# A change to a kernel

A Trainium2 kernel in raw Bass. Each change is traced through the code before it is run; then its result is given, and at the end why.

## The inputs

From the reference program:

~~~python
kernel_name = 'mk_xattn_ffn_d4_seqx_r4_22c72f'
~~~

The reference program's inputs, by name, type and shape:

~~~text
x: float32 [8, 256, 256]
ctx_768: float32 [8, 256, 192]
mask_BxS2_bf1: bool [8, 256]
L0_xattn_Wq: float32 [256, 256]
L0_xattn_Wk: float32 [192, 256]
L0_xattn_Wv: float32 [192, 256]
L0_xattn_Wo: float32 [256, 256]
L0_ffn_Wr: float32 [256, 8]
L0_ffn_W1: float32 [8, 256, 1024]
L0_ffn_W2: float32 [8, 1024, 256]
L1_xattn_Wv: float32 [128, 256]
L1_xattn_bv: float32 [128]
L1_xattn_Wt: float32 [128, 192]
L1_xattn_bt: float32 [128]
L1_ffn_wqkv: float32 [2, 256, 1536]
L1_ffn_q_scale: float32 [2, 64]
L1_ffn_k_scale: float32 [2, 64]
L1_ffn_wo: float32 [2, 512, 256]
L1_ffn_ln_g: float32 [2, 256]
L1_ffn_ln_b: float32 [2, 256]
L1_ffn_w1: float32 [2, 256, 1364]
L1_ffn_b1: float32 [2, 1364]
L1_ffn_w2: float32 [2, 682, 256]
L1_ffn_b2: float32 [2, 256]
L2_xattn_Wq: float32 [256, 256]
L2_xattn_bq: float32 [256]
L2_xattn_Wk: float32 [192, 256]
L2_xattn_bk: float32 [256]
L2_xattn_Wv: float32 [192, 256]
L2_xattn_bv: float32 [256]
L2_xattn_Wo: float32 [256, 256]
L2_xattn_bo: float32 [256]
L2_xattn_scale: float32 [1]
L2_ffn_Wg: float32 [256, 8]
L2_ffn_W1: float32 [8, 256, 1024]
L2_ffn_b1: float32 [8, 1024]
L2_ffn_W2: float32 [8, 1024, 256]
L2_ffn_b2: float32 [8, 256]
L2_ffn_Ws1: float32 [256, 1024]
L2_ffn_bs1: float32 [1024]
L2_ffn_Ws2: float32 [1024, 256]
L2_ffn_bs2: float32 [256]
L3_xattn_Wq: float32 [256, 256]
L3_xattn_Wk: float32 [192, 256]
L3_xattn_Wv: float32 [192, 256]
L3_xattn_Wo: float32 [256, 256]
L3_xattn_bo: float32 [256]
L3_ffn_router_weight: float32 [16, 256]
L3_ffn_router_bias: float32 [16]
L3_ffn_w_gate: float32 [16, 128, 256]
L3_ffn_w_up: float32 [16, 128, 256]
L3_ffn_w_down: float32 [16, 256, 128]
~~~

## The kernel

This version passes the check below. Parts that the changes do not touch are left out, as marked.

~~~python
from contextlib import ExitStack
import numpy as np
import concourse.bass as bass
from concourse import mybir
F32 = mybir.dt.float32
BF16 = mybir.dt.bfloat16
F32R = mybir.dt.float32r
U8, U32, I32 = mybir.dt.uint8, mybir.dt.uint32, mybir.dt.int32
ALU = mybir.AluOpType
ACT = mybir.ActivationFunctionType
AX_X = mybir.AxisListType.X
ds = bass.ds
P = 128
B, S, D = 8, 256, 256
T = B * S
NT = T // P
KD = D // P
DC = 192
KC = [P, DC - P]
GROUP = 512
NG = T // GROUP
TPG = GROUP // P
# ... lines 23 to 25 left out
E, FF = 8, 1024
FC = FF // P
CAP = int(1.25 * T / E)
SLOT_ROWS = -(-(2 * T // P + E - 1) // 8) * 8 * P
E3, I3, NGRP3, TOPG3, TOPK3, SCALED3 = 16, 128, 4, 2, 4, 2.5
HSIM = 128
DEPTH, LH, LD, WIN = 2, 8, 64, 128
INNER = LH * LD
HID = int(D * 4 * 2 / 3)
HC_FF = -(-HID // P)
HPAD = HC_FF * P
QK_SCALE = 8.0
SIGNALS = """dve_step dve_pair pool_step variance powered normed turned xT_put kept mask_step ctx_staged qk_proj
qk_put v_proj v_put scored max_put max_turned q_topped scored_T exped weighed summed o_normed o_turned o_put y_done
y_added logits logitsT_put shifted chosen counted h_done h_put gated expert_used squared sq_summed rooted z_staged
# ... lines 41 to 51 stand in the diff
        self.sem, self.base = sem, base
    def __call__(self, n):
        return self.sem, self.base + n
    def spent(self, n):
        self.base += n
# ... lines 57 to 69 left out
        self.nc, self.ctx, self.dram, self.counts, self.tensors = nc, ctx, dram, {}, 0
# ... lines 71 to 74 left out
        self.xT = self.sb("xn_T", [P, KD, T])
        self.xn = self.sb("xn_tok", [P, NT, D])
        self.ctxT = self.sb("ctx_T", [P, 2, T])
        self.eye = self.sb("eye", [P, 3 * P])
        self.ident = self.eye[:, P:2 * P]
# ... lines 80 to 82 left out
        self.zero = self.sb("zero", [P, 1, D])
        self.ps = ctx.enter_context(nc.psum_tensor("ps", [P, 8, 512], F32))
    def sb(self, name, shape, dt=F32, ctx=None):
        self.tensors += 1
        return (ctx or self.ctx).enter_context(self.nc.sbuf_tensor(f"{name}_{self.tensors}", shape, dt))
    def sig(self, name):
        return self.counts[name]
    def keep_busy(self, n, bank, wide=3):
        for _ in range(n):
            self.nc.tensor.matmul(self.ps[:, bank, 0:wide * P], self.ones[:],
                                  self.ones[:].unsqueeze(1).to_broadcast([P, wide, P]), start=True, stop=True)
# ... lines 94 to 101 left out
        def _(dve):
            raise_signals(dve, 0)
        @block.tensor
        def _(pe):
            raise_signals(pe, 1)
        @block.scalar
        def _(act):
            raise_signals(act, 2)
        @block.gpsimd
        def _(pool):
            raise_signals(pool, 3)
            nc.gpsimd.memset(c.ones[:], 1.0).then_inc(set_up.sem, 1)
            nc.gpsimd.memset(c.half[:, 0], 0.5).then_inc(set_up.sem, 1)
            nc.gpsimd.memset(c.half[:, 1], -0.5).then_inc(set_up.sem, 1)
            nc.gpsimd.memset(c.zero[:], 0.0).then_inc(set_up.sem, 1)
            pool.sem_inc(set_up.sem, START)
            pool.wait_ge(*set_up(4))
# ... lines 119 to 123 left out
        def _(sp):
            sp.dma_start(c.dram["out"], c.x[:]).then_inc(stored.sem, 16)
            sp.wait_ge(*stored(16))
# ... lines 127 to 132 left out
class Moments:
# ... lines 134 to 137 left out
    def join(self, dve, step, at, means, squares, quarter, mean, total):
# ... lines 139 to 142 left out
        step.link(dve, nc.vector.tensor_tensor(square, q0, q1, ALU.add))
# ... lines 144 to 153 stand in the diff
        def sb(name, shape):
            return c.sb("ln_" + name, shape, ctx=ctx)
        rstd, var = sb("rstd", [P, NT]), sb("var", [P, NT])
        moments = Moments(c, sb, [P, NT])
        block = ctx.enter_context(nc.Block(no_gpsimd_drain=True))
# ... lines 159 to 174 left out
        def _(pool):
            for n, (lo, hi) in enumerate(NORM_GROUPS):
                pool.wait_ge(*variance(n + 1))
                nc.gpsimd.tensor_tensor(rstd[:, lo:hi], var[:, lo:hi], c.half[:, 1, lo:hi], ALU.pow
                                        ).then_inc(powered.sem, 1)
            pool.wait_ge(*powered(len(NORM_GROUPS)))
        if fetch:
            @block.sync
            def _(sp):
                fetch(sp)
# ... lines 185 to 191 stand in the diff
                    pe.wait_ge(*normed(t + 1))
                    for k in range(KD):
# ... lines 194 to 200 stand in the diff
                    act.wait_ge(*turned(t + 1))
                    nc.scalar.copy(c.xT[:, :, t * P:(t + 1) * P],
                                   c.ps[:, t % RING, 0:D].rearrange("p (k t) -> p k t", k=KD)).then_inc(put.sem, 1)
    stepped.spent(count[0])
    for sgn, n in ((variance, len(NORM_GROUPS)), (powered, len(NORM_GROUPS)), (normed, NT)):
        sgn.spent(n)
# ... lines 207 to 212 stand in the diff
    variance, powered = c.sig("variance"), c.sig("powered")
    raised, raised_put, first_set, first_made = c.sig("stats_raised"), c.sig("raised_put"), c.sig("first_set"), c.sig(
        "first_made")
    normed, turned, put = c.sig("normed"), c.sig("turned"), c.sig("xT_put")
    RING, H = 4, D // 2
    S_BANK, R_BANK, F_BANK = 5, 6, 5
    count = [0]
    with ctx:
        def sb(name, shape):
            return c.sb("sn_" + name, shape, ctx=ctx)
        half, var = sb("half", [P, 2, NT, 2]), sb("var", [P, NT])
        mr, up, first = sb("mr", [P, 2, NT]), sb("up", [P, 2, NT]), sb("first", [1, B])
        zn = sb("zn", [P, NT, D])
        by_half, by_row = Moments(c, lambda n, s: sb("h" + n, s), [P, NT, 2]), Moments(c, sb, [P, NT])
        block = ctx.enter_context(nc.Block(no_gpsimd_drain=True))
# ... lines 228 to 257 left out
        def _(pool):
            for n, (lo, hi) in enumerate(NORM_GROUPS):
                pool.wait_ge(*variance(n + 1))
                nc.gpsimd.tensor_tensor(mr[:, 1, lo:hi], var[:, lo:hi], c.half[:, 1, lo:hi], ALU.pow
                                        ).then_inc(powered.sem, 1)
            pool.wait_ge(*powered(len(NORM_GROUPS)))
        @block.sync
        def _(sp):
            fetch(sp)
# ... lines 267 to 315 left out
def xattn_phase(c, tag, masked=False, scale=0.25, biased=False, scale_in=False):
    nc, ctx, dram = c.nc, ExitStack(), c.dram
# ... lines 318 to 321 left out
    (loaded, mstep, k_proj, k_put, k_rest, q_proj, q_put, q_rest, stepped, variance, powered, normed, turned, x_put, v_proj, v_put, scored, max_put, max_turned, topped, scored_T, exped, weighed, o_put, o_turned, inverted, o_normed, on_turned, on_put, y_done, y_added, bias_added) = (
        c.sig(n) for n in names)
# ... lines 324 to 328 left out
    PAIRS, HALF, CH, HPCH, SLOTS = HEADS // 2, HEADS // 2, 4, 4, 8
# ... lines 330 to 338 left out
    with ctx:
        def sb(name, shape, dt=F32):
            return c.sb("xa_" + name, shape, dt, ctx)
# ... lines 342 to 365 left out
        block = ctx.enter_context(nc.Block(no_gpsimd_drain=True))
        S_BANK, M_BANK, O_BANK, Y_BANK, W_BANK = 0, 3, 5, 6, 7
# ... lines 368 to 406 left out
                sp.dma_start(c.eye[:], dram["ident"]).then_inc(ident_in.sem, 16)
# ... lines 408 to 478 left out
                                 ).then_inc(c.sig("scratch_zeroed").sem, 16)
# ... lines 480 to 858 left out
            def add(b):
                dve.wait_ge(*y_done(b + 1))
                if biased:
                    dve.wait_ge(*bias_added(b + 1))
                xb = c.x[:, 2 * b:2 * b + 2].rearrange("p t d -> p (t d)")
                nc.vector.tensor_tensor(xb, xb, c.ps[:, Y_BANK], ALU.add).then_inc(y_added.sem, 1)
# ... lines 865 to 927 left out
    for par in range(2):
# ... lines 929 to 937 left out
def rank_rule(nc, dve, step, v, gt, eq, tri, rank):
    shape = [P, v.shape[1], v.shape[2], v.shape[2]]
    other, own = v.unsqueeze(2).to_broadcast(shape), v.unsqueeze(3).to_broadcast(shape)
    step.mark(nc.vector.tensor_tensor(gt, other, own, ALU.is_gt))
    step.link(dve, nc.vector.tensor_tensor(eq, other, own, ALU.is_equal))
# ... lines 943 to 970 stand in the diff
        m, s = sb("m", [P, NT]), sb("s", [P, NT])
        before, run = sb("before", [P, 2, NT, E]), sb("run", [P, NT, E])
        kept, spare, place = sb("kept", [P, NT]), sb("spare", [P, NT]), sb("place", [P, 2, NT])
        total, over = sb("total", [P, E]), sb("over", [P, E, NT - 1])
# ... lines 975 to 995 stand in the diff
            nc.tensor.matmul(c.ps[:, 7, NT * E:2 * NT * E], c.ones[:], flat, start=True, stop=True
                             ).then_inc(counted.sem, 1)
            if shared:
# ... lines 999 to 1007 stand in the diff
            if shared:
                shared.activate(act, 0)
        @block.vector
# ... lines 1011 to 1018 stand in the diff
                                    ).then_inc(shifted.sem, 1)
# ... lines 1020 to 1077 left out
                                                       s[:].unsqueeze(1).to_broadcast([P, 2, NT]), ALU.mult))
            if shared:
# ... lines 1080 to 1176 stand in the diff
    def rise(self, pe, g):
        nc, c = self.c.nc, self.c
        pe.wait_ge(*self.w_in(64))
        for f in range(FC):
            pe.wait_ge(*self.h_put(FC * g + max(f - 1, 0)))
# ... lines 1182 to 1184 left out
            ins.then_inc(self.h_done.sem, 1)
    def fall(self, pe, g):
# ... lines 1187 to 1189 left out
        for tt in range(TPG):
# ... lines 1191 to 1195 left out
            ins.then_inc(self.y_done.sem, 1)
    def activate(self, act, g):
        act.wait_ge(*self.w_in(64))
        for f in range(FC):
            act.wait_ge(*self.h_done(FC * g + f + 1))
            self.c.nc.scalar.activation(self.h[:, f], self.c.ps[:, f % 2, :], ACT.Silu, bias=self.b1[:, f:f + 1]
                                        ).then_inc(self.h_put.sem, 1)
    def add(self, dve, g):
        c = self.c
        for tt in range(TPG):
            dve.wait_ge(*self.y_done(TPG * g + tt + 1))
# ... lines 1207 to 1214 stand in the diff
        self.h_put.spent(FC * NG)
        self.y_done.spent(TPG * NG)
        self.y_added.spent(TPG * NG)
def expert_phases(c, tag):
    nc, ctx, first = c.nc, ExitStack(), tag == "L0f_"
    top = 1 if first else 2
# ... lines 1221 to 1229 stand in the diff
        firsts = c.sb("firsts", [1, E + 1], I32, ctx)
        passed = c.sb("passed", [P, NT], ctx=ctx) if first else None
        w1 = c.sb("ex_w1", [P, 2, KD, FF], ctx=ctx)
        w2 = c.sb("ex_w2", [P, 2, FC, D], ctx=ctx)
# ... lines 1234 to 1255 stand in the diff
                    e = 2 * i + par
# ... lines 1257 to 1265 stand in the diff
                for sgn, n in signals:
                    eng.wait_ge(*sgn(used * n))
# ... lines 1268 to 1335 stand in the diff
                                                   ).then_inc(summed.sem, 1)
                dve.wait_ge(*summed(top * t + top))
# ... lines 1338 to 1352 stand in the diff
        back[par + 2].spent(16 * top * QUART)
    h_done.spent(FC * tiles)
# ... lines 1355 to 1397 left out
        v, gt, eq = q.choice[:, at], q.gt[:, at], q.eq[:, at]
# ... lines 1399 to 1414 left out
class GroupedRouter:
    def __init__(self, c, ctx):
        def sb(name, shape):
            return c.sb("gr_" + name, shape, F32, ctx)
        n, per = E3, E3 // NGRP3
        self.wr, self.cw = sb("wr", [P, KD, n]), sb("cw", [P, NT, n])
        self.tri4, self.tri16, self.bias = sb("tri4", [P, per, per]), sb("tri16", [P, n, n]), sb("bias", [P, 1, n])
# ... lines 1422 to 1431 stand in the diff
    h_put, h_lead, h_rest = c.sig("h_put"), c.sig("h_lead_put"), c.sig("h_rest_put")
    y_done, y_added, joined = c.sig("y_done"), c.sig("y_added"), c.sig("x_joined")
    UP = KD * I3
    WE = 2 * UP + D
    LG_BANK, PARKED, FIRST_JOIN = 7, 3, 4
    count = [0]
    with ctx:
# ... lines 1439 to 1442 left out
        sg, h = (c.sb("ge_" + n, [P, 2, GROUP], ctx=ctx) for n in ("gate", "h"))
# ... lines 1444 to 1456 stand in the diff
                expert(e, e % 2, True, None)
# ... lines 1458 to 1471 left out
        def _(sp):
            with sp.Fori(0, E3 // 2 - 1) as i:
                for par in range(2):
                    e = 2 * i + par
                    sp.wait_ge(*w_rest(e + 1))
                    sp.dma_start(w[:, par], c.dram["L3f_w"][ds(e + 2, 1)].squeeze(0)).then_inc(w_in[par].sem, 16)
        @block.tensor
        def _(pe):
# ... lines 1480 to 1493 left out
            def expert(e, par, more, parks):
                for g in range(NG):
# ... lines 1496 to 1498 left out
                    pe.wait_ge(*y_added(n * TPG))
                    if isinstance(e, int) and e == 0 and g == 0:
                        pe.wait_ge(*scored(1))
                    for tt in range(TPG):
                        rows = slice(tt * P, (tt + 1) * P)
                        for a, (hp, wp) in enumerate(((hh, wh), (hl, wh), (hh, wl))):
# ... lines 1505 to 1512 stand in the diff
        def _(act):
# ... lines 1514 to 1522 stand in the diff
                    act.wait_ge(*y_done((e - 1) * NG * TPG))
                nc.scalar.copy(wh[:, par], w[:, par]).then_inc(w_lead.sem, 1)
            def gate(e, par, g):
                n = e * NG + g
                act.wait_ge(*h_done(n + 1))
                act.wait_ge(*h_put(n - 1))
# ... lines 1529 to 1534 left out
            def expert(e, par, more, parks):
                for g in range(NG):
# ... lines 1537 to 1540 left out
                    act.wait_ge(*h_put(n + 1))
                    act.wait_ge(*y_done(TPG * (n - 1)))
                    nc.scalar.copy(hh[:, g % 2], h[:, g % 2]).then_inc(h_lead.sem, 1)
                    if g == 1 and more:
# ... lines 1545 to 1560 stand in the diff
            def rest_x(g):
                cols = slice(g * GROUP, (g + 1) * GROUP)
# ... lines 1563 to 1583 left out
        def _(dve):
# ... lines 1585 to 1590 left out
            def expert(e, par, more, parks):
                if parked(e):
                    return
                for g in range(NG):
# ... lines 1595 to 1603 left out
                    for tt in range(TPG):
                        dve.wait_ge(*y_done(TPG * n + tt + 1))
                        t = g * TPG + tt
                        nc.vector.scalar_tensor_tensor(c.x[:, t], c.ps[:, 4 + tt, 0:D], q.cw[:, t, ds(e, 1)],
                                                       c.x[:, t], ALU.mult, ALU.add).then_inc(y_added.sem, 1)
                    if parks:
                        dve.wait_ge(*y_added((n + 1) * TPG))
                        t = n - (FIRST_JOIN if parks == (0, 1) else FIRST_JOIN + 4) * NG
                        xt = c.x[:, ds(t, 1)].squeeze(1)
                        for m, a in enumerate(parks):
                            if m:
                                dve.wait_ge(*joined(2 * t + m))
                            nc.vector.scalar_tensor_tensor(xt, park[a][:, ds(t, 1)].squeeze(1),
                                                           q.cw[:, ds(t, 1), a],
# ... lines 1618 to 1632 stand in the diff
    joined.spent(PARKED * NT)
# ... lines 1634 to 1641 left out
def similarity_phase(c):
    nc, ctx = c.nc, ExitStack()
    loaded, projected = c.sig("weights_in"), c.sig("qk_proj")
    squared, summed, rooted, inverted, spread = (c.sig(n) for n in ("squared", "sq_summed", "rooted", "inverted",
                                                                    "spread"))
    dotted, added, step_s = c.sig("y_done"), c.sig("y_added"), c.sig("dve_step")
# ... lines 1648 to 1650 left out
        def sb(name, shape):
            return c.sb("si_" + name, shape, F32, ctx)
# ... lines 1653 to 1659 left out
        norm_phase(c, fetch=fetch)
        block = ctx.enter_context(nc.Block(no_gpsimd_drain=True))
# ... lines 1662 to 1723 left out
        def _(pool):
            for s in range(B):
                pool.wait_ge(*inverted(s // H + 1))
                pool.wait_ge(*dotted(s - 1))
                for kt in range(2):
                    ins = nc.gpsimd.tensor_scalar(diag[:, s % 2, kt], c.ident, inv[:, s, 1, kt:kt + 1], None, ALU.mult)
                ins.then_inc(spread.sem, 1)
            pool.wait_ge(*spread(B))
# ... lines 1732 to 1763 left out
    nc, ctx, dram = c.nc, ExitStack(), c.dram
# ... lines 1765 to 1771 left out
        def sb(name, shape):
            return c.sb("lp_" + name, shape, F32, ctx)
# ... lines 1774 to 1778 left out
        block = ctx.enter_context(nc.Block(no_gpsimd_drain=True))
        SETUP = 6
        @block.sync
        def _(sp):
            sp.dma_start(gain[:], dram["L1f_gain"][d].partition_broadcast(P)).then_inc(loaded.sem, 16)
            sp.dma_start(rope[:], dram["rope"]).then_inc(loaded.sem, 16)
            fetch(sp)
# ... lines 1786 to 1943 left out
def local_weighing(c, d, z, zstats, qT, kT, v, wo, mask, w, w_in):
    nc, ctx, dram = c.nc, ExitStack(), c.dram
# ... lines 1946 to 1948 left out
     weighed, o_put, y_done, added) = (c.sig(n) for n in names)
    HC = INNER // P
    AHEAD = 4
    with ctx:
        def sb(name, shape, dt=F32):
            return c.sb("lw_" + name, shape, dt, ctx)
# ... lines 1955 to 1960 left out
        block = ctx.enter_context(nc.Block(no_gpsimd_drain=True))
# ... lines 1962 to 1968 left out
        def _(sp):
            sp.dma_start(w[:], dram["L1f_w1"][d]).then_inc(w_in.sem, 16)
# ... lines 1971 to 1995 left out
            def turn(i, h):
                pe.wait_ge(*p_normed(LH * i + h + 1))
                pe.wait_ge(*p_put(LH * i + h - 1))
                for n in range(3):
                    ins = nc.tensor.transpose(c.ps[:, 7 * (1 - h % 2), n * P:(n + 1) * P],
                                              pr[:, h % AHEAD, n * P:(n + 1) * P], c.ident[:])
                ins.then_inc(p_turned.sem, 1)
# ... lines 2003 to 2053 left out
            def put(i, h):
                act.wait_ge(*p_turned(LH * i + h + 1))
                act.wait_ge(*weighed(LH // 2 * i + h // 2))
                nc.scalar.copy(pT[:, h % 2], c.ps[:, 7 * (1 - h % 2), 0:3 * WIN]).then_inc(p_put.sem, 1)
# ... lines 2058 to 2149 left out
    nc, ctx, dram = c.nc, ExitStack(), c.dram
    loaded, affine_in, joined = c.sig("weights_in"), c.sig("affine_in"), c.sig("x_joined")
    h_done, gated, h_put = c.sig("h_done"), c.sig("gated"), c.sig("h_put")
    y_done, added = c.sig("y_done"), c.sig("y_added")
    with ctx:
        def sb(name, shape):
            return c.sb("lf_" + name, shape, F32, ctx)
        w2 = sb("w2", [P, HC_FF, D])
        b1, b2, affine = sb("b1", [P, 2, HC_FF]), sb("b2", [1, D]), sb("affine", [P, 2, KD])
# ... lines 2159 to 2171 left out
        block = ctx.enter_context(nc.Block(no_gpsimd_drain=True))
# ... lines 2173 to 2218 left out
            def lead_x(g):
                cols = slice(g * GROUP, (g + 1) * GROUP)
                nc.scalar.copy(xh[:, :, cols], c.xT[:, :, cols]).then_inc(x_lead.sem, 1)
# ... lines 2222 to 2292 left out
            def _(sp):
                sp.wait_ge(*w_rest(NH))
                sp.dma_start(w1[:], dram["L1f_wqkv"][d + 1]).then_inc(c.sig("local_weights_in").sem, 16)
# ... lines 2296 to 2311 left out
        w_in, zstats = c.sig("local_weights_in"), c.sb("lo_stats", [P, NT, 2, 2, 3], ctx=ctx)
        def fetch(sp):
            sp.dma_start(w[:], c.dram["L1f_wqkv"][0]).then_inc(w_in.sem, 16)
        norm_phase(c, transposed=False, fetch=fetch)
# ... lines 2316 to 2325 left out
    for tag, w1, w2 in (("L0f_", a["L0_ffn_W1"], a["L0_ffn_W2"]),
                        ("L2f_", a["L2_ffn_W1"], a["L2_ffn_W2"])):
# ... lines 2328 to 2342 left out
    w1 = np.zeros((DEPTH, D, 2, HPAD), f4)
# ... lines 2344 to 2348 left out
    b1 = a["L1_ffn_b1"].reshape(DEPTH, 2, HID)
# ... lines 2350 to 2387 left out
def _chunked(a, rows=P):
# ... lines 2389 to 2416 left out
    arrays, dram = {}, {}
    for name, a in _layouts(inputs).items():
        arrays[f"in_{name}_dram"] = a
        dram[name] = nc.dram_tensor(f"in_{name}_dram", a.shape, _mybir.dt.from_np(a.dtype), kind="ExternalInput").ap()
    out = nc.dram_tensor("out_0_dram", (B, S, D), _mybir.dt.float32, kind="ExternalOutput").ap()
    dram["out"] = out.rearrange("b (t p) d -> p (b t) d", p=P)
    for name, rows in (("rows_in", SLOT_ROWS + T), ("rows_out", SLOT_ROWS)):
        dram[name] = nc.dram_tensor(name, (rows, D), _mybir.dt.float32, kind="Internal").ap()
    for name in ("x_keys", "x_queries"):
        dram[name] = nc.dram_tensor(name, (B, 2 * D, S), _mybir.dt.float32, kind="Internal").ap()
# ... lines 2427 to 2430 left out
~~~

## The check

Each version is built for the chip and then run in the instruction-level simulator with its race detector on. The run must end, and the outputs must be finite and agree with the reference within bounds. A version can fail by a data race, a semaphore race, a deadlock, NaN or inf, wrong values, a read of memory that it has not written, or a refusal by the build. The simulator fills memory that was never written with NaN and refuses most reads of bytes that still belong to an earlier tile. The race detector takes semaphore waits and drains, with what follows from them, as order. Queue order serves between TensorE's matmuls and transposes, except in the row-tile case below; on another engine it does not order a compute instruction's write after an earlier compute instruction's read, whatever the distance. It also counts as data races, when nothing orders them, two engines on one PSUM bank and 32-partition quadrant, reads included; two matmuls from different row tiles of one tiling mode into one bank and quadrant; and two Pool instructions in which different Q7 cores both read or both write the same 16 partitions, the cores being counted from each operand's start partition. A wait on an engine's compute instruction covers its earlier compute instructions. Most reads of SBUF or PSUM bytes last written under another tensor's name are refused, padding included.

## Change 1, to the kernel above

~~~diff
--- before.py
+++ after.py
@@ -41,11 +41,11 @@
 h_turned qkv_done lengthed q_rotated k_rotated qk_turned max_negated p_turned p_put inverted set_up
 q_rest_put k_rest_put spread y_put q_staged v_staged p_normed x_lead_put
 x_rest_put w_lead_put w_rest_put h_lead_put h_rest_put k_proj k_put q_proj q_put consts_set any_key mask_rows_set wq_scaled on_turned on_put bias_added halves_joined halves_shifted stats_raised raised_put first_set
-first_made x_joined""".split()
+first_made x_joined sh_h_done sh_h_put sh_y_done sh_y_added""".split()
 DMA_SIGNALS = """loaded weights_in even_expert_in odd_expert_in shifted_in stored shared_in
 rows_sent scratch_zeroed even_part_in odd_part_in tile_stored quarter0_back quarter1_back quarter2_back
 quarter3_back output_weights_in local_weights_in affine_in keys_sent queries_sent rows_set key_weights_in query_weights_in mask_in first_context_in context_in first_x_in x_in ident_in first_keys_in second_keys_in third_keys_in even_queries_in odd_queries_in lower_max_in
-upper_max_in lower_max_sent upper_max_sent""".split()
+upper_max_in lower_max_sent upper_max_sent router_in tile_in""".split()
 START = 8
 class Signal:
     def __init__(self, sem, base):
@@ -144,10 +144,11 @@
         step.mark(nc.vector.tensor_scalar(mean, both, 0.5, None, ALU.mult))
         step.link(dve, nc.vector.scalar_tensor_tensor(scaled, diff, float(quarter), diff, ALU.mult, ALU.mult))
         return nc.vector.tensor_tensor(total, scaled, square, ALU.add)
-def norm_phase(c, transposed=True, fetch=None):
+def norm_phase(c, transposed=True, fetch=None, router=None):
     nc, ctx = c.nc, ExitStack()
     stepped, variance, powered = c.sig("dve_step"), c.sig("variance"), c.sig("powered")
     normed, turned, put = c.sig("normed"), c.sig("turned"), c.sig("xT_put")
+    logits, router_in = c.sig("logits"), c.sig("router_in")
     RING = 4
     count = [0]
     with ctx:
@@ -185,7 +186,15 @@
         if transposed:
             @block.tensor
             def _(pe):
-                c.keep_busy(1, 7)
+                def find_logits(t):
+                    wr, n, bank = router
+                    pe.wait_ge(*put(t + 1))
+                    for k in range(KD):
+                        ins = nc.tensor.matmul(c.ps[:, bank, t * n:(t + 1) * n], c.xT[:, k, t * P:(t + 1) * P], wr[:, k],
+                                               start=(k == 0), stop=(k == KD - 1))
+                    if t == NT - 1:
+                        ins.then_inc(logits.sem, 1)
+                c.keep_busy(1, 5)
                 for t in range(NT):
                     if t >= RING:
                         pe.wait_ge(*put(t - RING + 1))
@@ -194,7 +203,15 @@
                         ins = nc.tensor.transpose(c.ps[:, t % RING, k * P:(k + 1) * P], c.xn[:, t, k * P:(k + 1) * P],
                                                   c.ident[:])
                     ins.then_inc(turned.sem, 1)
-                    c.keep_busy(1, 7, 1)
+                    if not router:
+                        c.keep_busy(1, 5, 1)
+                        continue
+                    if t == 1:
+                        pe.wait_ge(*router_in(16))
+                    if t:
+                        find_logits(t - 1)
+                if router:
+                    find_logits(NT - 1)
             @block.scalar
             def _(act):
                 for t in range(NT):
@@ -207,6 +224,8 @@
     if transposed:
         turned.spent(NT)
         put.spent(NT)
+    if router:
+        router_in.spent(16)
 def shifted_norm_phase(c, z, zstats, w_in, affine, fetch):
     nc, ctx = c.nc, ExitStack()
     stepped, halves, shifted = c.sig("dve_step"), c.sig("halves_joined"), c.sig("halves_shifted")
@@ -943,28 +962,14 @@
     step.link(dve, nc.vector.tensor_tensor(eq, eq, tri.unsqueeze(1).to_broadcast(shape), ALU.mult))
     step.link(dve, nc.vector.tensor_tensor(gt, gt, eq, ALU.add))
     step.link(dve, nc.vector.tensor_reduce(rank, gt, AX_X, ALU.add))
-def logits_on_pe(c, pe, wr, lgT, n, made, copied, lg_bank=2):
-    nc = c.nc
-    for g in range(NG):
-        if g >= 2:
-            pe.wait_ge(*copied(g - 1))
-        for k in range(KD):
-            ins = nc.tensor.matmul(c.ps[0:n, g % 2, :], wr[:, k], c.xT[:, k, g * GROUP:(g + 1) * GROUP],
-                                   start=(k == 0), stop=(k == KD - 1))
-        ins.then_inc(made.sem, 1)
-    pe.wait_ge(*copied(NG))
-    for t in range(NT):
-        ins = nc.tensor.transpose(c.ps[:, lg_bank, t * n:(t + 1) * n], lgT[0:n, t * P:(t + 1) * P],
-                                  c.ident[0:n, 0:n])
-    ins.then_inc(made.sem, 1)
-def softmax_router(c, tag, top, weights, slots, rows_back, firsts, passed=None, shared=None):
+def softmax_router(c, tag, top, weights, slots, rows_back, firsts, prefetch, passed=None, shared=None):
     nc, ctx = c.nc, ExitStack()
-    loaded, made, copied, step_s = c.sig("weights_in"), c.sig("logits"), c.sig("logitsT_put"), c.sig("dve_step")
+    loaded, made, step_s = c.sig("weights_in"), c.sig("logits"), c.sig("dve_step")
     shifted, exped, chosen, counted = c.sig("shifted"), c.sig("exped"), c.sig("chosen"), c.sig("counted")
     with ctx:
         def sb(name, shape):
             return c.sb("ro_" + name, shape, F32, ctx)
-        wr, lgT, tri = sb("wr", [P, KD, E]), sb("lgT", [P, T]), sb("tri", [P, E, E])
+        wr, tri = sb("wr", [P, KD, E]), sb("tri", [P, E, E])
         upto, edges, own_row = sb("upto", [P, P]), sb("edges", [P, NT - 1]), sb("own_row", [P, NT])
         v, pr, hot = sb("v", [P, NT, E]), sb("pr", [P, NT, E]), sb("hot", [P, 2, NT, E])
         gt, eq, rank = sb("gt", [P, NT, E, E]), sb("eq", [P, NT, E, E]), sb("rank", [P, NT, E])
@@ -975,21 +980,21 @@
         n_tiles, first, less = sb("n_tiles", [P, E]), sb("first", [P, E]), sb("less", [P, E, E])
         count = [0]
         def fetch(sp):
-            sp.dma_start(wr[:], c.dram[tag + "wr"]).then_inc(loaded.sem, 16)
+            sp.dma_start(wr[:], c.dram[tag + "wr"]).then_inc(c.sig("router_in").sem, 16)
             sp.dma_start(upto[:], c.dram["upto"]).then_inc(loaded.sem, 16)
             sp.dma_start(own_row[:], c.dram["own_row"]).then_inc(loaded.sem, 16)
             for dst, name in ((tri, "tri8"), (edges, "tile_edges")):
                 sp.dma_start(dst[:], c.dram[name].partition_broadcast(P)).then_inc(loaded.sem, 16)
             if shared:
                 shared.fetch(sp)
-        norm_phase(c, fetch=fetch)
+            prefetch(sp)
+        norm_phase(c, fetch=fetch, router=(wr[:], E, 6))
         block = ctx.enter_context(nc.Block(no_gpsimd_drain=True))
         @block.tensor
         def _(pe):
-            pe.wait_ge(*loaded(80))
-            logits_on_pe(c, pe, wr, lgT, E, made, copied, lg_bank=6)
             if shared:
                 shared.rise(pe, 0)
+            pe.wait_ge(*loaded(64))
             pe.wait_ge(*chosen(1))
             flat = hot[:, top - 1].rearrange("p t e -> p (t e)")
             nc.tensor.matmul(c.ps[:, 7, 0:NT * E], upto[:], flat, start=True, stop=True)
@@ -999,9 +1004,6 @@
                 shared.fall(pe, 0)
         @block.scalar
         def _(act):
-            for g in range(NG):
-                act.wait_ge(*made(g + 1))
-                nc.scalar.copy(lgT[0:E, g * GROUP:(g + 1) * GROUP], c.ps[0:E, g % 2, :]).then_inc(copied.sem, 1)
             act.wait_ge(*shifted(1))
             nc.scalar.activation(pr[:].rearrange("p t e -> p (t e)"), v[:].rearrange("p t e -> p (t e)"),
                                  ACT.Exp).then_inc(exped.sem, 1)
@@ -1011,8 +1013,8 @@
         def _(dve):
             step = Steps(step_s)
             per_token = [P, NT, E]
-            dve.wait_ge(*made(NG + 1))
-            dve.wait_ge(*loaded(80))
+            dve.wait_ge(*made(1))
+            dve.wait_ge(*loaded(64))
             lg = c.ps[:, 6, 0:NT * E].rearrange("p (t e) -> p t e", e=E)
             step.link(dve, nc.vector.tensor_reduce(m[:], lg, AX_X, ALU.max))
             nc.vector.tensor_tensor(v[:], lg, m[:].unsqueeze(2).to_broadcast(per_token), ALU.subtract
@@ -1080,97 +1082,20 @@
                 shared.add(dve, 0)
             count[0] = step.n
     step_s.spent(count[0])
-    loaded.spent(80)
-    made.spent(NG + 1)
-    copied.spent(NG)
+    loaded.spent(64)
+    made.spent(1)
     for sgn in (shifted, exped, chosen, counted):
         sgn.spent(1)
 def tile_count(top):
     return top * T // P + E - 1
-def dispatch_phase(c, tag, top, slots, passed, xgT, load, shared=None):
-    nc, ctx = c.nc, ExitStack()
-    PART = 4
-    parts = -(-tile_count(top) // PART)
-    assert parts % 2 == 0
-    sent, zeroed, in_par = c.sig("rows_sent"), c.sig("scratch_zeroed"), [c.sig("even_part_in"), c.sig("odd_part_in")]
-    turned, put, passing = c.sig("turned"), c.sig("xT_put"), c.sig("dve_step")
-    with ctx:
-        xg = c.sb("di_rows", [P, 2, PART, D], ctx=ctx)
-        block = ctx.enter_context(nc.Block(no_gpsimd_drain=True))
-        @block.gpsimd
-        def _(pool):
-            pool.wait_ge(*zeroed(16 * B))
-            for t in range(NT):
-                for n in range(top):
-                    nc.gpsimd.indirect_dma_start(c.dram["rows_in"], bass.IndirectOffsetOnAxis(slots[:, n, t:t + 1], 0),
-                                                 c.xn[:, t], None).then_inc(sent.sem, 16)
-            pool.wait_ge(*sent(16 * top * NT))
-        @block.sync
-        def _(sp):
-            load(sp, 1, 1)
-            if not shared:
-                load(sp, 0, 0)
-            sp.wait_ge(*sent(16 * top * NT))
-            rows = c.dram["rows_in"][0:parts * PART * P].rearrange("(a p) d -> p a d", p=P)
-            with sp.Fori(0, parts // 2) as i:
-                for s in range(2):
-                    sp.wait_ge(*turned(2 * i + s - 1))
-                    sp.dma_start(xg[:, s], rows[:, ds((2 * i + s) * PART, PART)]).then_inc(in_par[s].sem, 16)
-            if shared:
-                shared.finish(sp)
-                load(sp, 0, 0)
-        @block.tensor
-        def _(pe):
-            if shared:
-                with pe.Fori(1, NG) as g:
-                    shared.rise(pe, g)
-                    shared.fall(pe, g)
-            with pe.Fori(0, parts // 2) as i:
-                for s in range(2):
-                    pe.wait_ge(*in_par[s](16 * i + 16))
-                    pe.wait_ge(*put(2 * i + s - 1))
-                    for a in range(PART):
-                        for k in range(KD):
-                            ins = nc.tensor.transpose(c.ps[:, 6 * s + a // 2, (a % 2 * KD + k) * P:(a % 2 * KD + k + 1) * P],
-                                                      xg[:, s, a, k * P:(k + 1) * P], c.ident[:])
-                    ins.then_inc(turned.sem, 1)
-        @block.scalar
-        def _(act):
-            if shared:
-                with act.Fori(1, NG) as g:
-                    shared.activate(act, g)
-            with act.Fori(0, parts // 2) as i:
-                for s in range(2):
-                    act.wait_ge(*turned(2 * i + s + 1))
-                    nc.scalar.copy(xgT[:, ds((2 * i + s) * PART, PART)].rearrange("p a k t -> p (a k t)"),
-                                   c.ps[:, 6 * s:6 * s + 2].rearrange("p b n -> p (b n)")).then_inc(put.sem, 1)
-        @block.vector
-        def _(dve):
-            if shared:
-                with dve.Fori(1, NG) as g:
-                    shared.add(dve, g)
-            else:
-                with dve.Fori(0, NT) as t:
-                    xt = c.x[:, ds(t, 1)].squeeze(1)
-                    nc.vector.scalar_tensor_tensor(xt, c.xn[:, ds(t, 1)].squeeze(1), passed[:, ds(t, 1)], xt, ALU.mult,
-                                                   ALU.add).then_inc(passing.sem, 1)
-    sent.spent(16 * top * NT)
-    turned.spent(parts)
-    put.spent(parts)
-    for par in range(2):
-        in_par[par].spent(16 * (parts // 2))
-    if shared:
-        shared.spent()
-    else:
-        passing.spent(NT)
 class SharedExpert:
     def __init__(self, c, ctx, w1, w2, b1):
         self.c, self.w1, self.w2, self.b1 = c, w1, w2, b1
         self.b2 = c.sb("sh_b2", [1, D], ctx=ctx)
         self.h = c.sb("sh_h", [P, FC, GROUP], ctx=ctx)
         self.w_in = c.sig("shared_in")
-        self.h_done, self.h_put, self.y_done, self.y_added = (c.sig(n) for n in ("h_done", "h_put", "y_done",
-                                                                                "y_added"))
+        self.h_done, self.h_put, self.y_done, self.y_added = (c.sig("sh_" + n) for n in ("h_done", "h_put", "y_done",
+                                                                                        "y_added"))
     def fetch(self, sp):
         for dst, name in ((self.w1, "w1s"), (self.w2, "w2s"), (self.b1, "b1s"), (self.b2[:], "b2s")):
             sp.dma_start(dst, self.c.dram["L2f_" + name]).then_inc(self.w_in.sem, 16)
@@ -1207,8 +1132,8 @@
             xt = c.x[:, ds(g * TPG + tt, 1)].squeeze(1)
             c.nc.vector.scalar_tensor_tensor(xt, c.ps[:, 2 + tt, 0:D], 0.1, xt, ALU.mult, ALU.add
                                              ).then_inc(self.y_added.sem, 1)
-    def finish(self, sp):
-        sp.wait_ge(*self.y_done(TPG * NG))
+    def finish(self, eng):
+        eng.wait_ge(*self.y_added(TPG * NG))
     def spent(self):
         self.w_in.spent(64)
         self.h_done.spent(FC * NG)
@@ -1221,9 +1146,12 @@
     tiles = tile_count(top)
     loads = 2 if first else 4
     QUART = NT // 4
+    TURN_BANK, Y_BANK = 6, 4
     w_in, h_done, h_put = [c.sig("even_expert_in"), c.sig("odd_expert_in")], c.sig("h_done"), c.sig("h_put")
     y_done, y_put, summed = c.sig("y_done"), c.sig("y_put"), c.sig("y_added")
     out_stored, back = c.sig("tile_stored"), [c.sig(f"quarter{q}_back") for q in range(4)]
+    sent, zeroed, tile_in = c.sig("rows_sent"), c.sig("scratch_zeroed"), c.sig("tile_in")
+    turned, put, passing = c.sig("turned"), c.sig("xT_put"), c.sig("dve_step")
     with ctx:
         weights = c.sb("weights", [P, top, NT], ctx=ctx)
         slots, rows_back = (c.sb(n, [P, top, NT], U32, ctx) for n in ("slots", "rows_back"))
@@ -1234,22 +1162,28 @@
         b1 = c.sb("ex_b1", [P, 2, FC], ctx=ctx)
         b2 = c.sb("ex_b2", [P, 2, D], ctx=ctx)
         shared = None if first else SharedExpert(c, ctx, w1[:, 0], w2[:, 0], b1[:, 0])
-        softmax_router(c, tag, top, weights, slots, rows_back, firsts, passed, shared)
-        xgT = c.sb("ex_tiles", [P, tiles + 1, KD, P], ctx=ctx)
-        def load(sp, e, par):
-            parts = [(w1[:, par], "w1"), (w2[:, par], "w2")]
-            parts += [] if first else [(b1[:, par], "b1")]
+        def held(e_par):
+            return e_par if first else 1 - e_par
+        def load(sp, e, buf):
+            parts = [(w1[:, buf], "w1"), (w2[:, buf], "w2")]
+            parts += [] if first else [(b1[:, buf], "b1")]
             for dst, name in parts:
-                sp.dma_start(dst, c.dram[tag + name][ds(e, 1)].squeeze(0)).then_inc(w_in[par].sem, 16)
+                sp.dma_start(dst, c.dram[tag + name][ds(e, 1)].squeeze(0)).then_inc(w_in[buf].sem, 16)
             if not first:
-                sp.dma_start(b2[:, par], c.dram[tag + "b2"][ds(e, 1)].squeeze(0).partition_broadcast(P)
-                             ).then_inc(w_in[par].sem, 16)
-        dispatch_phase(c, tag, top, slots, passed, xgT, load, shared)
-        h = c.sb("ex_h", [P, FC, P], ctx=ctx)
+                sp.dma_start(b2[:, buf], c.dram[tag + "b2"][ds(e, 1)].squeeze(0).partition_broadcast(P)
+                             ).then_inc(w_in[buf].sem, 16)
+        def prefetch(sp):
+            load(sp, 0, held(0))
+            if first:
+                load(sp, 1, held(1))
+        softmax_router(c, tag, top, weights, slots, rows_back, firsts, prefetch, passed, shared)
+        rows = c.sb("ex_rows", [P, tiles, D], ctx=ctx)
+        stage, xT, h = (c.sb("ex_" + n, s, ctx=ctx) for n, s in (("stage", [P, D]), ("xT", [P, KD, P]),
+                                                               ("h", [P, FC, P])))
         block = ctx.enter_context(nc.Block(no_gpsimd_drain=True))
-        out_rows = c.dram["rows_out"].rearrange("(a p) d -> p a d", p=P)
+        in_rows, out_rows = (c.dram[n].rearrange("(a p) d -> p a d", p=P) for n in ("rows_in", "rows_out"))
         def tile_of(n):
-            return xgT[:, ds(n, 1)].squeeze(1)
+            return rows[:, ds(n, 1)].squeeze(1)
         def experts(eng, body, after=None, pairs=(0, E // 2)):
             with eng.Fori(*pairs) as i:
                 for par in range(2):
@@ -1257,9 +1191,9 @@
                     lo = eng.value_load(firsts[0:1, ds(e, 1)], min_val=0, max_val=tiles)
                     hi = eng.value_load(firsts[0:1, ds(e + 1, 1)], min_val=0, max_val=tiles)
                     with eng.Fori(lo, hi) as n:
-                        body(n, par, i)
+                        body(n, held(par), i)
                     if after:
-                        after(e, par)
+                        after(e, held(par))
         def for_spare_tiles(eng, signals):
             used = eng.value_load(firsts[0:1, E:E + 1], min_val=0, max_val=tiles)
             with eng.Fori(used, tiles):
@@ -1268,68 +1202,102 @@
                     eng.sem_inc(sgn.sem, n)
         @block.sync
         def _(sp):
-            def store(n, par, pair, spare=False):
-                if not spare:
-                    sp.wait_ge(*y_put(n + 1))
-                sp.dma_start(out_rows[:, ds(n, 1)].squeeze(1), tile_of(n).rearrange("p k t -> p (k t)")
-                             ).then_inc(out_stored.sem, 16)
-            def load_next(e, par):
-                load(sp, e + 2, par)
+            def store(n, buf, pair):
+                sp.wait_ge(*y_put(n + 1))
+                sp.dma_start(out_rows[:, ds(n, 1)].squeeze(1), tile_of(n)).then_inc(out_stored.sem, 16)
+            def load_next(e, buf):
+                load(sp, e + 2, buf)
+            if shared:
+                shared.finish(sp)
+                load(sp, 1, held(1))
             experts(sp, store, load_next, (0, E // 2 - 1))
             experts(sp, store, None, (E // 2 - 1, E // 2))
             with sp.Fori(sp.value_load(firsts[0:1, E:E + 1], min_val=0, max_val=tiles), tiles) as n:
-                store(n, 0, 0, spare=True)
+                sp.dma_start(out_rows[:, ds(n, 1)].squeeze(1), c.zero[:, 0]).then_inc(out_stored.sem, 16)
         @block.tensor
         def _(pe):
-            def ffn(n, par, pair):
-                pe.wait_ge(*w_in[par](pair * 16 * loads + 16 * loads))
+            def turn(n):
+                pe.wait_ge(*tile_in(16 * n + 16))
+                for k in range(KD):
+                    ins = nc.tensor.transpose(c.ps[:, TURN_BANK, k * P:(k + 1) * P], stage[:, k * P:(k + 1) * P],
+                                              c.ident[:])
+                ins.then_inc(turned.sem, 1)
+            def ffn(n, buf, pair):
+                pe.wait_ge(*w_in[buf](pair * 16 * loads + 16 * loads))
+                pe.wait_ge(*put(n + 1))
                 for f in range(FC):
                     if f >= 4:
                         pe.wait_ge(*h_put(FC * n + f - 3))
                     for k in range(KD):
-                        ins = nc.tensor.matmul(c.ps[:, f % 4, 0:P], w1[:, par, k, f * P:(f + 1) * P],
-                                               tile_of(n)[:, k], start=(k == 0), stop=(k == KD - 1))
+                        ins = nc.tensor.matmul(c.ps[:, f % 4, 0:P], w1[:, buf, k, f * P:(f + 1) * P], xT[:, k],
+                                               start=(k == 0), stop=(k == KD - 1))
                     ins.then_inc(h_done.sem, 1)
+                turn(n + 1)
                 pe.wait_ge(*y_put(n))
                 for f in range(FC):
                     pe.wait_ge(*h_put(FC * n + f + 1))
-                    ins = nc.tensor.matmul(c.ps[:, 4, 0:D], h[:, f], w2[:, par, f], start=(f == 0),
+                    ins = nc.tensor.matmul(c.ps[:, Y_BANK, 0:D], h[:, f], w2[:, buf, f], start=(f == 0),
                                            stop=(f == FC - 1))
                 ins.then_inc(y_done.sem, 1)
+            if shared:
+                with pe.Fori(1, NG) as g:
+                    shared.rise(pe, g)
+                    shared.fall(pe, g)
+            turn(0)
+            if shared:
+                shared.finish(pe)
             experts(pe, ffn)
-            for_spare_tiles(pe, [(h_done, FC), (y_done, 1)])
+            for_spare_tiles(pe, [(h_done, FC), (y_done, 1), (turned, 1)])
             pe.wait_ge(*back[2](16 * top * QUART))
             c.keep_busy(8, 0)
         @block.scalar
         def _(act):
-            def activate(n, par, pair):
+            def put_tile(n):
+                act.wait_ge(*turned(n + 1))
+                nc.scalar.copy(xT[:].rearrange("p k t -> p (k t)"), c.ps[:, TURN_BANK, 0:D]).then_inc(put.sem, 1)
+            def activate(n, buf, pair):
                 for f in range(FC):
                     if not first and f == 0:
-                        act.wait_ge(*w_in[par](pair * 16 * loads + 16 * loads))
+                        act.wait_ge(*w_in[buf](pair * 16 * loads + 16 * loads))
                     act.wait_ge(*h_done(FC * n + f + 1))
                     nc.scalar.activation(h[:, f], c.ps[:, f % 4, 0:P], ACT.Relu if first else ACT.Silu,
-                                         bias=0.0 if first else b1[:, par, f:f + 1]).then_inc(h_put.sem, 1)
+                                         bias=0.0 if first else b1[:, buf, f:f + 1]).then_inc(h_put.sem, 1)
+                put_tile(n + 1)
+            if shared:
+                with act.Fori(1, NG) as g:
+                    shared.activate(act, g)
+            put_tile(0)
             experts(act, activate)
-            for_spare_tiles(act, [(h_put, FC)])
+            for_spare_tiles(act, [(h_put, FC), (put, 1)])
         @block.vector
         def _(dve):
-            def put_out(n, par, pair):
-                y = tile_of(n).rearrange("p k t -> p (k t)")
+            def put_out(n, buf, pair):
                 if not first:
-                    dve.wait_ge(*w_in[par](pair * 16 * loads + 16 * loads))
+                    dve.wait_ge(*w_in[buf](pair * 16 * loads + 16 * loads))
                 dve.wait_ge(*y_done(n + 1))
                 if first:
-                    nc.vector.tensor_copy(y, c.ps[:, 4, 0:D]).then_inc(y_put.sem, 1)
+                    nc.vector.tensor_copy(tile_of(n), c.ps[:, Y_BANK, 0:D]).then_inc(y_put.sem, 1)
                 else:
-                    nc.vector.tensor_tensor(y, c.ps[:, 4, 0:D], b2[:, par], ALU.add).then_inc(y_put.sem, 1)
+                    nc.vector.tensor_tensor(tile_of(n), c.ps[:, Y_BANK, 0:D], b2[:, buf], ALU.add
+                                            ).then_inc(y_put.sem, 1)
+            if shared:
+                with dve.Fori(1, NG) as g:
+                    shared.add(dve, g)
+            else:
+                with dve.Fori(0, NT) as t:
+                    xt = c.x[:, ds(t, 1)].squeeze(1)
+                    nc.vector.scalar_tensor_tensor(xt, c.xn[:, ds(t, 1)].squeeze(1), passed[:, ds(t, 1)], xt, ALU.mult,
+                                                   ALU.add).then_inc(passing.sem, 1)
             experts(dve, put_out)
             for_spare_tiles(dve, [(y_put, 1)])
+            if first:
+                dve.wait_ge(*passing(NT))
             for t in range(NT):
                 if t % QUART == 0:
                     dve.wait_ge(*back[t // QUART](16 * top * QUART))
                 xt = c.x[:, t]
                 for n in range(top):
-                    got = xgT[:, t].rearrange("p k t -> p (k t)") if n else c.xn[:, t]
+                    got = rows[:, t] if n else c.xn[:, t]
                     if n:
                         dve.wait_ge(*summed(top * t + n))
                     nc.vector.scalar_tensor_tensor(xt, got, weights[:, n, t:t + 1], xt, ALU.mult, ALU.add
@@ -1338,15 +1306,35 @@
                 tile_stats(c, t)
         @block.gpsimd
         def _(pool):
+            pool.wait_ge(*zeroed(16 * B))
+            for t in range(NT):
+                for n in range(top):
+                    nc.gpsimd.indirect_dma_start(c.dram["rows_in"], bass.IndirectOffsetOnAxis(slots[:, n, t:t + 1], 0),
+                                                 c.xn[:, t], None).then_inc(sent.sem, 16)
+            pool.wait_ge(*sent(16 * top * NT))
+            pool.dma_start(stage[:], in_rows[:, 0]).then_inc(tile_in.sem, 16)
+            with pool.Fori(1, tiles + 1) as n:
+                pool.wait_ge(*tile_in(16 * n))
+                pool.wait_ge(*turned(n))
+                pool.dma_start(stage[:], in_rows[:, ds(n, 1)].squeeze(1)).then_inc(tile_in.sem, 16)
+            pool.wait_ge(*tile_in(16 * (tiles + 1)))
             pool.wait_ge(*out_stored(16 * tiles))
             for t in range(NT):
                 for n in range(top):
-                    got = xgT[:, t].rearrange("p k t -> p (k t)") if n else c.xn[:, t]
+                    got = rows[:, t] if n else c.xn[:, t]
                     nc.gpsimd.indirect_dma_start(got, None, c.dram["rows_out"][0:tiles * P],
                                                  bass.IndirectOffsetOnAxis(rows_back[:, n, t:t + 1], 0)
                                                  ).then_inc(back[t // QUART].sem, 16)
             for q in range(4):
                 pool.wait_ge(*back[q](16 * top * QUART))
+    sent.spent(16 * top * NT)
+    tile_in.spent(16 * (tiles + 1))
+    turned.spent(tiles + 1)
+    put.spent(tiles + 1)
+    if shared:
+        shared.spent()
+    else:
+        passing.spent(NT)
     for par in range(2):
         w_in[par].spent(16 * loads * (E // 2))
         back[par].spent(16 * top * QUART)
@@ -1422,10 +1410,9 @@
         self.score, self.choice, self.hot = (sb(m, [P, NT, n]) for m in ("score", "choice", "hot"))
         self.gt, self.eq, self.rank = sb("gt", [P, NT, n, n]), sb("eq", [P, NT, n, n]), sb("rank", [P, NT, n])
         self.gs, self.grank, self.s = sb("gs", [P, NT, NGRP3]), sb("grank", [P, NT, NGRP3]), sb("s", [P, NT])
-        self.lgT = self.gt[:].rearrange("p t a b -> p (t a b)")[:, 0:T]
 def grouped_layer(c):
     nc, ctx = c.nc, ExitStack()
-    loaded, made, copied, step_s = c.sig("weights_in"), c.sig("logits"), c.sig("logitsT_put"), c.sig("dve_step")
+    loaded, made, step_s = c.sig("weights_in"), c.sig("logits"), c.sig("dve_step")
     scored, lead_put, rest_put = c.sig("exped"), c.sig("x_lead_put"), c.sig("x_rest_put")
     w_in = [c.sig("even_expert_in"), c.sig("odd_expert_in")]
     w_lead, w_rest, h_done, gated = c.sig("w_lead_put"), c.sig("w_rest_put"), c.sig("h_done"), c.sig("gated")
@@ -1444,13 +1431,13 @@
         hh, hl = (c.sb("ge_" + n, [P, 2, GROUP], F32R, ctx) for n in ("hh", "hl"))
         park = [c.xn, c.ctxT[:].rearrange("p a (b d) -> p (a b) d", d=D), c.sb("ge_park", [P, NT, D], ctx=ctx)]
         def fetch(sp):
-            sp.dma_start(q.wr[:], c.dram["L3f_wr"]).then_inc(loaded.sem, 16)
+            sp.dma_start(q.wr[:], c.dram["L3f_wr"]).then_inc(c.sig("router_in").sem, 16)
             sp.dma_start(w[:, 0], c.dram["L3f_w"][0]).then_inc(w_in[0].sem, 16)
             sp.dma_start(q.bias[:], c.dram["L3f_bias"].partition_broadcast(P)).then_inc(loaded.sem, 16)
             sp.dma_start(q.tri4[:], c.dram["tri4"].partition_broadcast(P)).then_inc(loaded.sem, 16)
             sp.dma_start(q.tri16[:], c.dram["tri16"].partition_broadcast(P)).then_inc(loaded.sem, 16)
             sp.dma_start(w[:, 1], c.dram["L3f_w"][1]).then_inc(w_in[1].sem, 16)
-        norm_phase(c, fetch=fetch)
+        norm_phase(c, fetch=fetch, router=(q.wr[:], E3, LG_BANK))
         block = ctx.enter_context(nc.Block(no_gpsimd_drain=True))
         def experts(eng, expert):
             for e in range(FIRST_JOIN):
@@ -1505,8 +1492,6 @@
                             ins = nc.tensor.matmul(c.ps[:, 4 + tt, 0:D], hp[:, g % 2, rows], wp[:, par, 2 * UP:WE],
                                                    start=(a == 0), stop=(a == 2))
                         ins.then_inc(y_done.sem, 1)
-            pe.wait_ge(*loaded(64))
-            logits_on_pe(c, pe, q.wr, q.lgT, E3, made, copied, lg_bank=LG_BANK)
             rise(0, 0, 0)
             experts(pe, expert)
         @block.scalar
@@ -1514,9 +1499,6 @@
             def lead_x(g):
                 nc.scalar.copy(xh[:, :, g * GROUP:(g + 1) * GROUP], c.xT[:, :, g * GROUP:(g + 1) * GROUP]
                                ).then_inc(lead_put.sem, 1)
-            def copy_logits(g):
-                act.wait_ge(*made(g + 1))
-                nc.scalar.copy(q.lgT[0:E3, g * GROUP:(g + 1) * GROUP], c.ps[0:E3, g % 2, :]).then_inc(copied.sem, 1)
             def lead(e, par, pair):
                 act.wait_ge(*w_in[par](16 * pair + 16))
                 if not (isinstance(e, int) and e == 0):
@@ -1545,16 +1527,11 @@
                         lead(e + 1, 1 - par, (e + 1 - (1 - par)) // 2)
             lead_x(0)
             lead(0, 0, 0)
-            copy_logits(0)
-            copy_logits(1)
-            lead_x(1)
-            copy_logits(2)
-            copy_logits(3)
-            act.wait_ge(*made(NG + 1))
+            act.wait_ge(*made(1))
             nc.scalar.activation(q.score[:].rearrange("p t e -> p (t e)"), c.ps[:, LG_BANK, 0:NT * E3], ACT.Sigmoid
                                  ).then_inc(scored.sem, 1)
-            lead_x(2)
-            lead_x(3)
+            for g in range(1, NG):
+                lead_x(g)
             experts(act, expert)
         @block.gpsimd
         def _(pool):
@@ -1618,15 +1595,14 @@
                                                            xt, ALU.mult, ALU.add).then_inc(joined.sem, 1)
             step = Steps(step_s)
             dve.wait_ge(*scored(1))
-            dve.wait_ge(*loaded(64))
+            dve.wait_ge(*loaded(48))
             route_groups(dve, nc, step, q, lambda n: multiply(n // NG, n // NG % 2, n % NG))
             count[0] = step.n
             multiply(PARKED, PARKED % 2, 0)
             experts(dve, expert)
     step_s.spent(count[0])
-    loaded.spent(64)
-    made.spent(NG + 1)
-    copied.spent(NG)
+    loaded.spent(48)
+    made.spent(1)
     scored.spent(1)
     lead_put.spent(NG)
     rest_put.spent(NG)
~~~

### Trace

1. Hunks, in order.
- Signals: adds `sh_h_done`, `sh_h_put`, `sh_y_done`, `sh_y_added`, and the DMA signals `router_in`, `tile_in`.
- `norm_phase`: gains `router`; `find_logits` writes `ps[:, bank, t*n:(t+1)*n]` from `xT` and `wr`; `keep_busy` moves from bank 7 to bank 5.
- `logits_on_pe` and `lgT` go; the softmax router takes logits from bank 6; `loaded` 80 becomes 64; `made` counts 1; `prefetch(sp)` joins the fetch.
- `dispatch_phase` goes, with `xg` and `xgT`.
- `SharedExpert` uses the `sh_` signals; `finish` waits on `y_added`.
- `expert_phases`: `held`, `prefetch`, new `rows`, `stage`, `xT`, `h`; `TURN_BANK` 6, `Y_BANK` 4; Pool scatters, then stages tiles; spare tiles store `c.zero`.
- `grouped_layer`: router in bank 7, `loaded` 64 becomes 48.

2. Logits in `norm_phase`. At t=1 PE waits `router_in(16)`; `find_logits(0)` waits `put(1)`; the last call, `find_logits(15)`, waits `put(16)`. ACT's `put(t+1)` needs only `turned(t+1)`, issued earlier, so no cycle forms. Outputs span columns 0..128 of bank 6 (E=8) or 0..256 of bank 7 (E3=16). Does `start=True` for tile t+1 spoil tile t? The Trainium skill, "PSUM — Partial Sum Buffer", says it clears bits, not data, and matmuls complete in order. Tile t's group of two is closed by then. `keep_busy` uses bank 5, the ring banks 0..3. One increment on the last matmul meets `made(1)`.

3. DMA counts. Softmax fetch: `upto`, `own_row`, `tri8`, `tile_edges` give 64, waited in full by PE before the `upto` matmul and by DVE. Grouped fetch: bias, tri4, tri16 give 48. `shared.rise(pe, 0)` waits `w_in(64)` itself. The logits copies held ACT's waits on `made`; ACT's Exp still waits `shifted(1)`. In `grouped_layer`, the sigmoid waits `made(1)`; the other users of bank 7 in the expert loop are partly left out, and the printed `pe.wait_ge(*scored(1))` guards banks 4..7 for expert 0.

4. Weight buffers. L0: `held` is the identity, `loads`=2; prefetch loads experts 0 and 1; pair i waits 32i+32; total 128 = `16*loads*(E//2)`. L2: expert 0 goes to buffer 1 in prefetch, the shared expert holds buffer 0, and expert 1 loads into it after `shared.finish(sp)`, that is `sh_y_added(16)`. That follows the last `fall` matmul, which follows `h_put` and so ACT's read of `b1`. Pair i waits 64i+64; total 256. `load_next` follows `store`'s wait `y_put(n+1)`, which covers PE, ACT and DVE reads of that buffer. Whether an expert can have lo == hi rests on the lines that form `firsts`, which are left out.

5. Stage loop, counts. tiles = 2048/128+7 = 23 (L0), 4096/128+7 = 39 (L2). Pool issues tiles+1 loads, the last of tile index `tiles`: rows up to 3072 or 5120, inside `SLOT_ROWS + T` = 7168. Load n waits `tile_in(16n)` and `turned(n)`. `turn(0)` waits 16 and raises `turned` to 1; `ffn(0)` ends its first half with `turn(1)`, waiting 32, raising to 2; `ffn(n)` raises to n+2. After `used` tiles `turned` = used+1; spare trips add tiles−used, total tiles+1. `put` matches. One load is in flight at a time, so `tile_in` is unambiguous. Whether rows 4096..5119 of `rows_in` are zeroed rests on left-out lines; the old dispatch read parts*PART*P = 3072 and 5120 rows, the same extent.

6. Overwrites within a real tile. Bank 6: `turn(n+1)` follows `pe.wait_ge(*put(n + 1))`, so ACT's read of tile n is done. `xT`: `put_tile(n+1)` waits `turned(n+2)`, an increment on a PE instruction after the matmuls that read `xT`. `stage`: load n+1 waits `turned(n+1)`, the transpose of tile n. Banks 0..3: f<4 of tile n+1 follows the waits on `h_put(8n+8)`. `h`: activation waits `h_done`, after the previous second-half matmuls. Bank 4: `y_put(n)`. Each closes on its quoted wait.

7. Shared expert overlap in L2. `turn(0)` writes bank 6 while `add` reads banks 2..5 and `activate` reads 0..1; these are different banks. `shared.finish(pe)` precedes the first `ffn`, which covers banks 2..5 and, through `fall`, banks 0..1.

8. Spare trips. Take L0 with used = 20. `ffn(19)` runs `turn(20)`, reading `stage`, with an engine-attached increment 20→21. Then PE runs `for_spare_tiles(pe, [(h_done, FC), (y_done, 1), (turned, 1)])`. Each trip does `eng.wait_ge(*sgn(used * n))` and then `eng.sem_inc(sgn.sem, n)`. For `h_done` and `y_done`, used*n is the full real count. For `turned` the real count is used+1 = 21, but the wait is `turned(20)`, met before `turn(20)` was issued. Does the guard still cover `turn(20)`? The list order helps: `h_done(160)` and `y_done(20)` are waited first. `y_done` 20 is raised by the last second-half matmul of `ffn(19)`, issued after `turn(20)`, and a wait on an engine's compute instruction covers its earlier compute instructions. So `turn(20)` is complete before the `sem_inc` of `turned`. PE closes on `y_done(used)`.

9. The same on ACT: `for_spare_tiles(act, [(h_put, FC), (put, 1)])`. `activate(19)` ends with `put_tile(20)`, whose copy raises `put` 20→21. The guard waits `h_put(160)`, raised by the activation before the copy, then `put(20)`, met by `put_tile(19)`. Nothing waits for the copy. The Trainium skill, "PSUM — Partial Sum Buffer", says a sequencer instruction waits only for dispatch, so the `sem_inc` on `put` can land before the copy's increment. Value 21 is reachable by either. Does anyone wait at 21 or above? PE waits `put(n+1)` for n ≤ 19, at most 20. A later user waits above the spent base, needing all 24, and a block end lies between. The two increments are unordered with each other, but no printed wait falls in the ambiguous range. No spare trip touches bank 6 or `xT`.

10. Pool in spare trips. Load 21 waits `turned(21)`, the real `turn(20)`; load 22 waits `turned(22)`, a sequencer increment ordered by step 8, and `tile_in(352)` orders the writes of `stage`. Load 23 ends at `tile_in(384)`.

11. Gather. Pool waits `out_stored(16*tiles)`, then overwrites `c.xn` and `rows[:, t]`. Scatter reads of `xn` are closed by `sent`. In L0, DVE's `passed` loop reads `xn` before `put_out`; `y_put` then `store` then `out_stored` cover it. `passing(NT)` orders `c.x`. In L2, is `shared.add`'s write of `c.x` ordered before the final sum? `back` follows `out_stored`, `y_put`, a later DVE instruction, so yes. Spare stores read `c.zero`, set at start-up. `rows` costs 39 KiB against the old 40, plus 6 KiB of `stage`, `xT` and `h`, of which `h` existed; `xg` (8 KiB) and `lgT` go.

12. Weighing. Counts agree and each buffer reuse has a closing wait. The weakest place is ACT's spare `sem_inc` on `put`, guarded at used instead of used+1: it is unordered against the copy's increment, a possible semaphore race, yet no wait lies in that range. The riskiest new access is the single `stage` overwrite, closed by `pool.wait_ge(*turned(n))`. The forecast is a pass, with a semaphore race as the main alternative.

Verdict before the run: it passes the check (chance of passing: 57 in 100).

### Result

The version passed the check. It also gave the right result on a Trainium2 chip.

## Why change 1 passed

A near version read memory that it had not written, or went out of bounds:

~~~text
RuntimeError: Attempt to read data for sbuf tensor ex_rows_80 (id: 85) accessed memory that's potentially conflicting with
  - xa_qs_17 (line 87, 
~~~

From that version to this one:

~~~diff
--- before.py
+++ after.py
@@ -1203,7 +1203,6 @@
         @block.sync
         def _(sp):
-            def store(n, buf, pair, spare=False):
-                if not spare:
-                    sp.wait_ge(*y_put(n + 1))
+            def store(n, buf, pair):
+                sp.wait_ge(*y_put(n + 1))
                 sp.dma_start(out_rows[:, ds(n, 1)].squeeze(1), tile_of(n)).then_inc(out_stored.sem, 16)
             def load_next(e, buf):
@@ -1215,5 +1214,5 @@
             experts(sp, store, None, (E // 2 - 1, E // 2))
             with sp.Fori(sp.value_load(firsts[0:1, E:E + 1], min_val=0, max_val=tiles), tiles) as n:
-                store(n, 0, 0, spare=True)
+                sp.dma_start(out_rows[:, ds(n, 1)].squeeze(1), c.zero[:, 0]).then_inc(out_stored.sem, 16)
         @block.tensor
         def _(pe):
~~~

The most fragile place is the spare-tile store. In the kernel before the change, `store(n, 0, 0, spare=True)` read `tile_of(n)` from `xgT` (`ex_tiles`). There `dispatch_phase` had filled every tile under that name, 24 tiles for L0 and 40 for L2, through `nc.scalar.copy(xgT[:, ds((2 * i + s) * PART, PART)]...`.

The change removes that phase. Before the stores, the new `rows` (`ex_rows`) is written only by `put_out`, which `experts` runs for n in lo..hi, the used tiles. Slots from `used` to `tiles` still hold an earlier tensor's bytes.

The near version kept the spare store on `tile_of(n)`. The message names a read of `ex_rows_80` conflicting with `xa_qs_17`. It does not name the instruction, but the source of the spare store is all that differs between the two versions, and with `c.zero` there the read is no longer refused. The rule comes from the check and the message: most reads of SBUF or PSUM bytes last written under another tensor's name are refused.

The line that keeps this version right is `sp.dma_start(out_rows[:, ds(n, 1)].squeeze(1), c.zero[:, 0]).then_inc(out_stored.sem, 16)`. It reads `c.zero`, set by `nc.gpsimd.memset(c.zero[:], 0.0)` at set-up, and `out_stored` still reaches `16 * tiles`. The near version on a chip: not run. Its spare rows would likely carry stale bytes that matter only if `rows_back` points at them.

The trace in hindsight. The forecast was right. Step 11 named the deciding line, "Spare stores read `c.zero`", without noting that spare slots of `rows` stay unwritten; step 12 ranked `stage` riskiest instead.

Step 11's sizes are right, but "`xg` (8 KiB) and `lgT` go" frees nothing in the expert block: both were allocated in the contexts of earlier phases and were never live there.

Step 9's unordered `sem_inc` on `put` stands in this version; the checker did not flag it. Steps 3, 4 (lo == hi) and 5 (zeroing of `rows_in`) rested on left-out lines; the pass settles them for these inputs.

To carry over. When a change removes the phase that filled a whole tile buffer and a data-dependent loop now writes only the used slots, check every read of the spare slots, padding stores included, for a writer under that tensor's name.
